# A change to a kernel

A Trainium2 kernel in raw Bass. Each change is traced through the code before it is run; then its result is given, and at the end why.

## The kernel

This version passes the check below. Parts that the changes do not touch are left out, as marked.

~~~python
from contextlib import ExitStack
import concourse.bass as bass
from concourse import mybir
ACT = mybir.ActivationFunctionType
ALU = mybir.AluOpType
AX_X = mybir.AxisListType.X
F32 = mybir.dt.float32
I32 = mybir.dt.int32
ds = bass.ds
P = 128
D = 128
FE = 16
CH = 4
GE = CH * P
W = 64
BT = 4
BN = BT * P
START = 4
PAD_DST = -1000.0
LN_EPS = 1e-5
def done(n):
    return n + 1 + START
def build(nc, x, src, dst, ef, W1, b1, W2, b2, W3, b3, W4, b4, eps, V1, c1, V2, c2, gamma, beta, out):
    N, E = x.shape[0], src.shape[0]
    NG = -(-E // GE)
    NPAIR = NG // 2
    IT = NPAIR // 2
    assert NG % 4 == 0 and N % P and NG > P
    NT = -(-N // P)
    NPAD = NT * P
    NB = NT // BT
    TAIL = NT - NB * BT
    assert TAIL == 1 and NB % 2 == 0
    LAST_ROWS = N - (NT - 1) * P
# ... lines 35 to 38 left out
    A_d = nc.dram_tensor("src_term", (NPAD, D), F32).ap()
    B_d = nc.dram_tensor("dst_term", (NPAD, D), F32).ap()
    x1_d = nc.dram_tensor("layer1_input", (NPAD, D), F32).ap()
    with ExitStack() as ctx:
        def sb(name, shape, dt=F32):
            return ctx.enter_context(nc.sbuf_tensor(name, shape, dt))
        def sem(name):
            return ctx.enter_context(nc.semaphore(name))
# ... lines 47 to 51 left out
        ones = sb("ones", [P, P])
        iota_w = sb("iota_w", [P, W])
        iota_p = sb("iota_p", [P, 1])
        mhalf = sb("mhalf", [P, BT])
# ... lines 56 to 79 left out
        dst_rel = sb("dst_rel", [P, NG * CH])
# ... lines 81 to 84 left out
        node_col = sb("node_col", [P, NPAIR])
        xT = sb("xT", [P, NPAD])
# ... lines 87 to 92 stand in the diff
        idx = sb("idx", [P, 2, 2 * CH], I32)
        gath = sb("gath", [P, 4, CH * D])
        dst_bc = sb("dst_bc", [P, 2, GE], I32)
# ... lines 96 to 111 stand in the diff
        src_in = sem("src_in")
        dst_in = sem("dst_in")
        wef_in = sem("wef_in")
        w_in = sem("w_in")
        x_in = [sem(f"x_in{u}") for u in range(2)]
        A_out = [sem(f"A_out{u}") for u in range(2)]
        B_out = [sem(f"B_out{u}") for u in range(2)]
        gathered0 = [sem(f"gathered0_{s}") for s in range(4)]
        gathered1 = [sem(f"gathered1_{s}") for s in range(4)]
        dst_bc_in = [sem(f"dst_bc_in{u}") for u in range(2)]
        bwin_in = [sem(f"bwin_in{u}") for u in range(2)]
        ef_in = [sem(f"ef_in{u}") for u in range(2)]
# ... lines 124 to 129 stand in the diff
        zeroed = sem("zeroed")
        wef_zero = sem("wef_zero")
        src_prep = sem("src_prep")
        src_turned = sem("src_turned")
        src_ready = sem("src_ready")
        dst_prep = sem("dst_prep")
        dst_turned = sem("dst_turned")
        dst_ready = sem("dst_ready")
        base_turned = sem("base_turned")
        base_ready = sem("base_ready")
# ... lines 140 to 144 left out
        x_turned = counter("x_turned", "pe")
# ... lines 146 to 148 left out
        A_made = counter("A_made", "dve")
        B_made = counter("B_made", "act")
        staged0 = counter("staged0", "dve")
        ohT_made = counter("ohT_made", "dve")
        oh_made = counter("oh_made", "dve")
# ... lines 154 to 156 left out
        pre_made = counter("pre_made", "dve")
        msg_made = counter("msg_made", "act")
        sums_ps = counter("sums_ps", "pe")
        sums_added = counter("sums_added", "dve")
# ... lines 161 to 163 left out
        xb_made = counter("xb_made", "dve")
        v_made = counter("v_made", "dve")
        st_made = counter("st_made", "dve")
        mv_made = counter("mv_made", "dve")
        ve_made = counter("ve_made", "pool")
        rstd_made = counter("rstd_made", "pool")
        x1_made = counter("x1_made", "dve")
        x1_turned = counter("x1_turned", "pe")
        T_init = counter("T_init", "act")
        staged1 = counter("staged1", "dve")
        oh1_made = counter("oh1_made", "dve")
        agg_ps = counter("agg_ps", "pe")
# ... lines 176 to 179 left out
        rb_made = counter("rb_made", "dve")
        r_made = counter("r_made", "dve")
        rst_made = counter("rst_made", "dve")
        rmv_made = counter("rmv_made", "dve")
        rve_made = counter("rve_made", "pool")
        rrstd_made = counter("rrstd_made", "pool")
        rn_made = counter("rn_made", "dve")
        rg_made = counter("rg_made", "pool")
        rh_made = counter("rh_made", "pool")
        y_made = counter("y_made", "dve")
        yst_made = counter("yst_made", "dve")
        ymv_made = counter("ymv_made", "dve")
        yve_made = counter("yve_made", "pool")
        yrstd_made = counter("yrstd_made", "pool")
        o_made = counter("o_made", "dve")
# ... lines 195 to 220 stand in the diff
            return a.rearrange("(n a) -> n a", a=1)
        block = ctx.enter_context(nc.Block())
        @block.sync
        def _(sp):
            start_counters(sp, "sp")
            def load_rows(rows, of, s):
                sp.dma_start(rows[:, 0, :], of[0:P * GE].rearrange("(g e) -> g e", e=GE)).then_inc(s, 16)
                sp.dma_start(rows[0:GT - 1, 1, :],
                             of[P * GE:(NG - 1) * GE].rearrange("(g e) -> g e", e=GE)).then_inc(s, 16)
                sp.dma_start(rows[GT - 1:GT, 1, 0:LAST_E], row(of[(NG - 1) * GE:E])).then_inc(s, 16)
                sp.dma_start(rows[GT - 1:GT, 1, LAST_E:GE], row(of[E - (GE - LAST_E):E])).then_inc(s, 16)
            load_rows(src_rows, src, src_in)
# ... lines 233 to 257 stand in the diff
                    r = h * W + j * FE
                    sp.dma_start(wef[r:r + FE, j * D:(j + 1) * D], W1[2 * D:2 * D + FE, :]).then_inc(wef_in, 16)
# ... lines 260 to 266 stand in the diff
                    if last and h:
                        sp.dma_start(to[:, 0:LAST_E], row(dst[(NG - 1) * GE:E]).to_broadcast([W, LAST_E])) \
                            .then_inc(dst_bc_in[u], 16)
                        rest = GE - LAST_E
                        sp.dma_start(to[:, LAST_E:GE], row(dst[E - rest:E]).to_broadcast([W, rest])) \
                            .then_inc(dst_bc_in[u], 16)
                    else:
                        sp.dma_start(to, row(dst[ds((2 * k + h) * GE, GE)]).to_broadcast([W, GE])) \
                            .then_inc(dst_bc_in[u], 16)
                sp.wait_ge(pre_ps, done(2 * k - 3))
                for h in range(2):
                    at = sp.value_load(base_i[0:1, ds(2 * k + h, 1)], min_val=0, max_val=NPAD - W)
                    sp.dma_start(bwin[h * W:(h + 1) * W, u, :], B_d[ds(at, W), :]).then_inc(bwin_in[u], 16)
                sp.wait_ge(ef_turned, done(k - 2))
                to = ef_s[:, u, :].rearrange("p (h f) -> p h f", h=2)
                if last:
                    e0 = 2 * k * GE
                    sp.dma_start(to[:, 0, :], ef[e0:e0 + GE, :].rearrange("(p j) f -> p (j f)", j=CH)) \
                        .then_inc(ef_in[u], 16)
                    sp.dma_start(to[0:LAST_P, 1, :],
                                 ef[e0 + GE:E, :].rearrange("(p j) f -> p (j f)", j=CH)).then_inc(ef_in[u], 16)
                    sp.dma_start(to[LAST_P:P, 1, :],
                                 ef[0:GE - LAST_E, :].rearrange("(p j) f -> p (j f)", j=CH)) \
                        .then_inc(ef_in[u], 16)
# ... lines 291 to 323 stand in the diff
            g = nc.gpsimd
            g.memset(ident[:, :], 0.0).then_inc(id_zero, 1)
            g.memset(ones[:, :], 1.0)
            g.memset(mhalf[:, :], -0.5)
            g.iota(iota_w[:, :], [[1, W]], base=0, channel_multiplier=0, allow_small_or_imprecise_dtypes=True)
# ... lines 329 to 338 left out
            for u in range(2):
                pool.wait_ge(A_out[u], 16 * SLOT_BLOCKS[u])
            def gather(table, staged, used, gathered, k, u):
                pool.wait_ge(staged, done(k))
                pool.nop(nofuse=True)
                for h in range(2):
                    pool.wait_ge(used, done(2 * k + (h - 4)))
                    pool.nop(nofuse=True)
                    s = 2 * u + h
                    for j in range(CH):
                        g.indirect_dma_start(
# ... lines 350 to 368 stand in the diff
                                gamma_bc[:, :].unsqueeze(1).to_broadcast(bc), ALU.mult).then_inc(rg_made, 1)
# ... lines 370 to 377 stand in the diff
            a = nc.scalar
            for to, of in ((w2[:, :], W2), (w3[:, :, :], W3.rearrange("(h k) n -> k h n", h=2)), (w4[:, :], W4),
                           (v1[:, :], V1), (v2[:, :], V2),
                           (b4_bc[:, :], row(b4).to_broadcast([P, D])), (c2_bc[:, :], row(c2).to_broadcast([P, D])),
                           (gamma_bc[:, :], row(gamma).to_broadcast([P, D])),
                           (beta_bc[:, :], row(beta).to_broadcast([P, D])),
# ... lines 384 to 436 stand in the diff
            mm = nc.tensor.matmul
            def turn_rows(prep, turned):
                pe.wait_ge(prep, 1)
                for q, n in ((0, P), (1, GT)):
                    for j in range(CH):
                        last = nc.tensor.transpose(
                            bank[6 + q][:, j * P:j * P + n],
                            rows_f[0:n, q, :].rearrange("g (p j) -> g j p", j=CH)[:, j, :], ident[0:n, 0:n])
                last.then_inc(turned, 1)
# ... lines 446 to 464 stand in the diff
            mm(bank[0][:, 0:2 * P], ones[:, :], base_diag[:, :, :].rearrange("p q g -> p (q g)"),
               start=True, stop=True).then_inc(base_turned, 1)
            pe.wait_ge(w_in, 16 * 13)
            nc.tensor.transpose(bank[1][:, 0:D], w2[:, :], ident[:, :]).then_inc(w2_turned, 1)
            pe.wait_ge(w2_ready, 1)
            mm(bank[1][:, D:2 * D], w2t[:, :], w3[:, 1, :], start=True, stop=True)
            mm(bank[1][0:1, 2 * D:3 * D], b2_col[:, :], w3[:, 1, :], start=True, stop=True).then_inc(w23_ps, 1)
# ... lines 472 to 529 stand in the diff
                    s = 2 * u + h
                    pe.wait_ge(gathered1[s], 16 * CH * (t + 1))
# ... lines 532 to 547 stand in the diff
                    last = mm(bank[4 + u][:, j * D:(j + 1) * D], hid[:, u, j * P:(j + 1) * P], v2[:, :],
# ... lines 549 to 555 stand in the diff
            ve_ = nc.vector
            def cols_of(q, col, made):
                g0, n = (0, P) if q == 0 else (P, GT - 1)
                ps = bank[6 + q][:, :].rearrange("p (j g) -> p g j", j=CH)
                ve_.tensor_copy(col[:, g0 * CH:(g0 + n) * CH].rearrange("p (g j) -> p g j", j=CH), ps[:, 0:n, :])
                if q:
                    last_p = LAST_P if col is dst_col else P
                    return ve_.tensor_copy(col[0:last_p, (NG - 1) * CH:NG * CH], ps[0:last_p, n, :])
            def to_float(rows, landed, made):
                dve.wait_ge(landed, 16 * 4)
                ve_.tensor_copy(rows_f[:, 0, :], rows[:, 0, :])
                ve_.tensor_copy(rows_f[0:GT, 1, :], rows[0:GT, 1, :]).then_inc(made, 1)
            to_float(src_rows, src_in, src_prep)
            dve.wait_ge(consts, 1)
            dve.wait_ge(src_turned, 1)
# ... lines 571 to 581 stand in the diff
                    last = ve_.tensor_tensor(
                        As[:, u, 2 * q:2 * q + n, :],
# ... lines 584 to 590 stand in the diff
            for u in range(2):
                stage(u, u, staged0)
# ... lines 593 to 596 left out
            ve_.tensor_reduce(lo[:, 0:1], rows_f[:, 0, :], AX_X, ALU.min)
            ve_.tensor_reduce(lo[0:GT, 1:2], rows_f[0:GT, 1, :], AX_X, ALU.min).then_inc(rel_ready, 1)
            dve.wait_ge(rel_ready, 1)
            for q in range(2):
                last = ve_.tensor_scalar(base_diag[:, q, :], ident[:, :], lo[:, q:q + 1], float(NPAD - W),
# ... lines 602 to 617 left out
            for h in range(2):
                r = slice(h * W, (h + 1) * W)
                last = ve_.tensor_scalar(node_col[r, :], by_pair[r, :, h], iota_p[r, :], float(-h * W),
                                         ALU.add, ALU.add)
            last.then_inc(rel_ready, 1)
            dve.wait_ge(w2_turned, 1)
            ve_.tensor_copy(w2t[:, :], bank[1][:, 0:D]).then_inc(w2_ready, 1)
            dve.wait_ge(w23_ps, 1)
            ve_.tensor_copy(w23[:, :], bank[1][:, D:2 * D])
            dve.wait_ge(wef_zero, 1)
# ... lines 628 to 645 stand in the diff
                    dve.wait_ge(gathered0[s], 16 * CH * (t + 1))
                    dve.wait_ge(pre_ps, done(g))
# ... lines 648 to 653 stand in the diff
                    dve.wait_ge(sums_ps, done(g))
                    dve.wait_ge(sums_added, done(g - 1))
# ... lines 656 to 706 stand in the diff
                    dve.wait_ge(agg_ps, done(g))
                    dve.wait_ge(agg_added, done(g - 1))
# ... lines 709 to 733 stand in the diff
def kernel(**inputs):
    import numpy as np
# ... lines 736 to 749 left out
~~~

## The check

Each version is built for the chip and then run in the instruction-level simulator with its race detector on. The run must end, and the outputs must be finite and agree with the reference within bounds. A version can fail by a data race, a semaphore race, a deadlock, NaN or inf, wrong values, a read of memory that it has not written, or a refusal by the build. The simulator fills memory that was never written with NaN and refuses most reads of bytes that still belong to an earlier tile.

## Change 1, to the kernel above

~~~diff
--- before.py
+++ after.py
@@ -87,6 +87,7 @@
         S = sb("S", [P, 2, NPAD])
         T = sb("T", [P, NPAD])
         xs = sb("xs", [P, 2, BT, D])
+        xr = sb("xr", [P, 2, BT, D])
         xTs = sb("xTs", [P, 2, BN])
         As = sb("As", [P, 2, BT, D])
         Bs = sb("Bs", [P, 2, BT, D])
@@ -96,16 +97,17 @@
         bwin = sb("bwin", [P, 2, D])
         ef_s = sb("ef_s", [P, 2, 2 * CH * FE])
         ef_T = sb("ef_T", [P, 2, P])
-        oh = sb("oh", [P, 2, CH, W])
+        oh = sb("oh", [P, 4, CH, W])
         ohT = sb("ohT", [P, 2, GE])
         pre = sb("pre", [P, 2, CH * D])
-        msg = sb("msg", [P, 2, CH * D])
+        msg = sb("msg", [P, 4, CH * D])
         hid = sb("hid", [P, 2, BN])
         v = sb("v", [P, 2, BT, D])
-        st = sb("st", [P, 2, BT, 6])
-        mv = sb("mv", [P, 2, BT, 2])
-        ve = sb("ve", [P, 2, BT])
-        rstd = sb("rstd", [P, 2, BT])
+        y = sb("y", [P, 2, BT, D])
+        st = sb("st", [P, 2, 2, BT, 6])
+        mv = sb("mv", [P, 2, 2, BT, 2])
+        ve = sb("ve", [P, 2, 2, BT])
+        rstd = sb("rstd", [P, 2, 2, BT])
         nrm = sb("nrm", [P, 2, BT, D])
         bank = [ctx.enter_context(nc.psum_tensor(f"bank{i}", [P, 512], F32)) for i in range(8)]
         wab_in = sem("wab_in")
@@ -124,6 +126,7 @@
         x2_in = [sem(f"x2_in{u}") for u in range(2)]
         x1_out = [sem(f"x1_out{u}") for u in range(2)]
         x1_in = [sem(f"x1_in{u}") for u in range(2)]
+        xr_in = [sem(f"xr_in{u}") for u in range(2)]
         y_out = [sem(f"y_out{u}") for u in range(2)]
         id_zero = sem("id_zero")
         consts = sem("consts")
@@ -195,26 +198,37 @@
         def start_counters(eng, name):
             for s in counters.get(name, []):
                 eng.sem_inc(s, START)
-        def blocks(eng, body, peeled=False):
-            if peeled:
-                for u in range(2):
-                    body(u, u, 0, BT)
-            with eng.Fori(int(peeled), NB // 2) as t:
-                for u in range(2):
-                    body(2 * t + u, u, t, BT)
-            body(NB, 0, NB // 2, TAIL)
-        def pairs(eng, body):
-            with eng.Fori(0, IT) as t:
-                for u in range(2):
-                    body(2 * t + u, u, t)
+        def skewed(eng, items, stages, loop_to):
+            reach = max(lag for lag, _ in stages)
+            def step(s, parity, half):
+                for lag, body in stages:
+                    slot = (parity - lag) % 2
+                    if isinstance(s, int):
+                        if 0 <= s - lag < items:
+                            body(s - lag, slot, (s - lag) // 2)
+                    else:
+                        body(2 * half + (parity - lag), slot, half + (parity - lag - slot) // 2)
+            first = 2 + reach + reach % 2
+            for s in range(first):
+                step(s, s % 2, None)
+            with eng.Fori(first // 2, loop_to // 2) as half:
+                for parity in range(2):
+                    step(None, parity, half)
+            for s in range(loop_to, items + reach):
+                step(s, s % 2, None)
+        def blocks(eng, *stages):
+            def sized(body):
+                return lambda b, u, t: body(b, u, t, TAIL if isinstance(b, int) and b == NB else BT)
+            skewed(eng, NB + 1, [(lag, sized(body)) for lag, body in stages], NB)
+        def pairs(eng, *stages):
+            skewed(eng, NPAIR, stages, NPAIR - 2)
+        def is_last(k):
+            return isinstance(k, int) and k == NPAIR - 1
+        def again(t):
+            return not (isinstance(t, int) and t == 0)
         def cols(b, nt):
             return ds(b * BN, nt * P)
         SLOT_BLOCKS = [NB // 2 + 1, NB // 2]
-        x_v = x[0:NB * BN, :].rearrange("(n t p) d -> p n t d", t=BT, p=P)
-        A_v = A_d[0:NB * BN, :].rearrange("(n t p) d -> p n t d", t=BT, p=P)
-        B_v = B_d[0:NB * BN, :].rearrange("(n t p) d -> p n t d", t=BT, p=P)
-        x1_v = x1_d[0:NB * BN, :].rearrange("(n t p) d -> p n t d", t=BT, p=P)
-        o_v = out[0:NB * BN, :].rearrange("(n t p) d -> p n t d", t=BT, p=P)
         def row(a):
             return a.rearrange("(a n) -> a n", a=1)
         def col(a):
@@ -233,25 +247,32 @@
             sp.dma_start(wab[:, 0:D], W1[0:D, :]).then_inc(wab_in, 16)
             sp.dma_start(wab[:, D:2 * D], W1[D:2 * D, :]).then_inc(wab_in, 16)
             sp.dma_start(b1_bc[:, :], row(b1).to_broadcast([P, D])).then_inc(wab_in, 16)
-            for u in range(2):
-                sp.dma_start(xs[:, u, :, :], x_v[:, u, :, :]).then_inc(x_in[u], 16)
             load_rows(dst_rows, dst, dst_in)
-            def store_A(b, u):
-                sp.wait_ge(A_made, done(b))
-                sp.dma_start(A_v[:, ds(b, 1), :, :].rearrange("p a t d -> p (a t) d"),
-                             As[:, u, :, :]).then_inc(A_out[u], 16)
-            with sp.Fori(0, NB // 2 - 1) as t:
+            def load_block(of, to, loaded, read):
+                def body(b, u, t, nt):
+                    sp.wait_ge(read, done(b - 2))
+                    if nt == BT:
+                        sp.dma_start(to[:, u, :, :], of[0:NB * BN, :].rearrange("(n t p) d -> p n t d", t=BT, p=P)
+                                     [:, ds(b, 1), :, :].rearrange("p a t d -> p (a t) d")).then_inc(loaded[u], 16)
+                    else:
+                        sp.dma_start(to[0:LAST_ROWS, u, 0, :], of[NB * BN:N, :]).then_inc(loaded[u], 16)
+                return body
+            def store_block(eng, of, to, stored, made, rows=LAST_ROWS):
+                def body(b, u, t, nt):
+                    eng.wait_ge(made, done(b))
+                    if nt == BT:
+                        eng.dma_start(to[0:NB * BN, :].rearrange("(n t p) d -> p n t d", t=BT, p=P)
+                                      [:, ds(b, 1), :, :].rearrange("p a t d -> p (a t) d"),
+                                      of[:, u, :, :]).then_inc(stored[u], 16)
+                    else:
+                        eng.dma_start(to[NB * BN:NB * BN + rows, :], of[0:rows, u, 0, :]).then_inc(stored[u], 16)
+                return body
+            def landed(stored):
                 for u in range(2):
-                    sp.wait_ge(x_turned, done(2 * t + u))
-                    sp.dma_start(xs[:, u, :, :], x_v[:, ds(2 * t + (2 + u), 1), :, :]
-                                 .rearrange("p a t d -> p (a t) d")).then_inc(x_in[u], 16)
-                    store_A(2 * t + u, u)
-            sp.wait_ge(x_turned, done(NB - 2))
-            sp.dma_start(xs[0:LAST_ROWS, 0, 0, :], x[NB * BN:N, :]).then_inc(x_in[0], 16)
-            store_A(NB - 2, 0)
-            store_A(NB - 1, 1)
-            sp.wait_ge(A_made, done(NB))
-            sp.dma_start(A_d[NB * BN:NPAD, :], As[:, 0, 0, :]).then_inc(A_out[0], 16)
+                    sp.wait_ge(stored[u], 16 * SLOT_BLOCKS[u])
+            blocks(sp, (0, load_block(x, xs, x_in, x_turned)),
+                   (2, store_block(sp, As, A_d, A_out, A_made, P)),
+                   (2, store_block(sp, Bs, B_d, B_out, B_made, P)))
             sp.wait_ge(wef_zero, 1)
             for h in range(2):
                 for j in range(CH):
@@ -260,7 +281,8 @@
             sp.wait_ge(base_ready, 1)
             for u in range(2):
                 sp.wait_ge(B_out[u], 16 * SLOT_BLOCKS[u])
-            def load_pair(k, u, last):
+            def load_pair(k, u, t):
+                last = is_last(k)
                 sp.wait_ge(ohT_made, done(k - 2))
                 for h in range(2):
                     to = dst_bc[h * W:(h + 1) * W, u, :]
@@ -291,33 +313,12 @@
                 else:
                     sp.dma_start(to, ef[ds(2 * k * GE, 2 * GE), :].rearrange("(h p j) f -> p h (j f)", h=2, j=CH)) \
                         .then_inc(ef_in[u], 16)
-            with sp.Fori(0, IT - 1) as t:
-                for u in range(2):
-                    load_pair(2 * t + u, u, False)
-            for u in range(2):
-                load_pair(NPAIR - 2 + u, u, u == 1)
-            def node_blocks(load, loaded, made, store, stored):
-                for u in range(2):
-                    sp.dma_start(xs[:, u, :, :], load[:, u, :, :]).then_inc(loaded[u], 16)
-                def swap(b, u):
-                    sp.wait_ge(made, done(b))
-                    sp.dma_start(store[:, ds(b, 1), :, :].rearrange("p a t d -> p (a t) d"),
-                                 As[:, u, :, :]).then_inc(stored[u], 16)
-                with sp.Fori(0, NB // 2 - 1) as t:
-                    for u in range(2):
-                        swap(2 * t + u, u)
-                        sp.dma_start(xs[:, u, :, :], load[:, ds(2 * t + (2 + u), 1), :, :]
-                                     .rearrange("p a t d -> p (a t) d")).then_inc(loaded[u], 16)
-                swap(NB - 2, 0)
-                tail = load.tensor[NB * BN:N, :]
-                sp.dma_start(xs[0:LAST_ROWS, 0, 0, :], tail).then_inc(loaded[0], 16)
-                swap(NB - 1, 1)
-                sp.wait_ge(made, done(NB))
-                sp.dma_start(store.tensor[NB * BN:N, :], As[0:LAST_ROWS, 0, 0, :]).then_inc(stored[0], 16)
-                for u in range(2):
-                    sp.wait_ge(stored[u], 16 * SLOT_BLOCKS[u])
-            node_blocks(x_v, x2_in, x1_made, x1_v, x1_out)
-            node_blocks(x1_v, x1_in, o_made, o_v, y_out)
+            pairs(sp, (0, load_pair))
+            blocks(sp, (0, load_block(x, xs, x2_in, xb_made)), (3, store_block(sp, As, x1_d, x1_out, x1_made)))
+            landed(x1_out)
+            blocks(sp, (0, load_block(x1_d, xs, x1_in, rb_made)), (1, load_block(x1_d, xr, xr_in, y_made)),
+                   (3, store_block(sp, As, out, y_out, o_made)))
+            landed(y_out)
         @block.gpsimd
         def _(pool):
             start_counters(pool, "pool")
@@ -350,19 +351,18 @@
                             out=gath[:, s, j * D:(j + 1) * D], out_offset=None, in_=table[0:N, :],
                             in_offset=bass.IndirectOffsetOnAxis(ap=idx[:, u, h * CH + j:h * CH + j + 1], axis=0),
                         ).then_inc(gathered[s], 16)
-            pairs(pool, lambda k, u, t: gather(A_d, staged0, pre_made, gathered0, k, u))
-            def inv_std(b, u, nt, stats, plus_eps, made):
+            pairs(pool, (0, lambda k, u, t: gather(A_d, staged0, pre_made, gathered0, k, u)))
+            def inv_std(b, u, nt, n, stats, plus_eps, made):
                 pool.wait_ge(stats, done(b))
                 pool.nop(nofuse=True)
-                g.tensor_scalar_add(ve[:, u, 0:nt], mv[:, u, 0:nt, 1], LN_EPS).then_inc(plus_eps, 1)
+                g.tensor_scalar_add(ve[:, n, u, 0:nt], mv[:, n, u, 0:nt, 1], LN_EPS).then_inc(plus_eps, 1)
                 pool.wait_ge(plus_eps, done(b))
-                g.tensor_tensor(rstd[:, u, 0:nt], ve[:, u, 0:nt], mhalf[:, 0:nt], ALU.pow).then_inc(made, 1)
-            blocks(pool, lambda b, u, t, nt: inv_std(b, u, nt, mv_made, ve_made, rstd_made))
+                g.tensor_tensor(rstd[:, n, u, 0:nt], ve[:, n, u, 0:nt], mhalf[:, 0:nt], ALU.pow).then_inc(made, 1)
+            blocks(pool, (0, lambda b, u, t, nt: inv_std(b, u, nt, 0, mv_made, ve_made, rstd_made)))
             for u in range(2):
                 pool.wait_ge(x1_out[u], 16 * SLOT_BLOCKS[u])
-            pairs(pool, lambda k, u, t: gather(x1_d, staged1, agg_ps, gathered1, k, u))
+            pairs(pool, (0, lambda k, u, t: gather(x1_d, staged1, agg_ps, gathered1, k, u)))
             def affine(b, u, t, nt):
-                inv_std(b, u, nt, rmv_made, rve_made, rrstd_made)
                 pool.wait_ge(rn_made, done(b))
                 bc = [P, nt, D]
                 g.tensor_tensor(nrm[:, u, 0:nt, :], nrm[:, u, 0:nt, :],
@@ -370,8 +370,8 @@
                 pool.wait_ge(rg_made, done(b))
                 g.tensor_tensor(nrm[:, u, 0:nt, :], nrm[:, u, 0:nt, :],
                                 beta_bc[:, :].unsqueeze(1).to_broadcast(bc), ALU.add).then_inc(rh_made, 1)
-                inv_std(b, u, nt, ymv_made, yve_made, yrstd_made)
-            blocks(pool, affine)
+            blocks(pool, (0, lambda b, u, t, nt: inv_std(b, u, nt, 0, rmv_made, rve_made, rrstd_made)),
+                   (1, affine), (2, lambda b, u, t, nt: inv_std(b, u, nt, 1, ymv_made, yve_made, yrstd_made)))
         @block.scalar
         def _(act):
             start_counters(act, "act")
@@ -384,53 +384,50 @@
                            (b2_col[:, :], col(b2)), (b3_col[:, :], col(b3)), (c1_col[:, :], col(c1)),
                            (one_eps[:, :], row(eps).to_broadcast([P, 1]))):
                 act.dma_start(to, of).then_inc(w_in, 16)
-            def terms(b, u, t, nt):
+            def keep_xT(b, u, t, nt):
                 act.wait_ge(x_turned, done(b))
                 act.wait_ge(ab_ps, done(b - 2))
                 act.wait_ge(xT_kept, done(b - 2))
                 a.copy(xTs[:, u, 0:nt * P], bank[u][:, 0:nt * P]).then_inc(xTs_made, 1)
+            def keep_B(b, u, t, nt):
                 act.wait_ge(A_made, done(b))
-                if not (isinstance(t, int) and t == 0):
+                if again(t):
                     act.wait_ge(B_out[u], 16 * t)
                 for q in range(-(-nt // 2)):
                     n = min(2, nt - 2 * q)
                     last = a.copy(Bs[:, u, 2 * q:2 * q + n, :],
                                   bank[2 + 2 * u + q][:, :].rearrange("p (t d) -> p t d", t=2)[:, 0:n, D:])
                 last.then_inc(B_made, 1)
-                act.wait_ge(B_made, done(b))
-                if nt == BT:
-                    store = B_v[:, ds(b, 1), :, :].rearrange("p a t d -> p (a t) d")
-                    act.dma_start(store, Bs[:, u, :, :]).then_inc(B_out[u], 16)
-                else:
-                    act.dma_start(B_d[NB * BN:NPAD, :], Bs[:, u, 0, :]).then_inc(B_out[u], 16)
-            blocks(act, terms, peeled=True)
-            def messages(k, u, t):
+            blocks(act, (0, keep_xT), (1, keep_B))
+            def edge_features(k, u, t):
                 act.wait_ge(ef_turned, done(k))
                 act.wait_ge(pre_ps, done(2 * k - 3))
                 a.copy(ef_T[:, u, :], bank[4][:, 0:P]).then_inc(efT_made, 1)
+            def messages(k, u, t):
                 for h in range(2):
                     g = 2 * k + h
                     act.wait_ge(pre_made, done(g))
-                    act.wait_ge(sums_ps, done(g - 2))
-                    a.activation(msg[:, h, :], pre[:, h, :], ACT.Silu).then_inc(msg_made, 1)
-            pairs(act, messages)
+                    act.wait_ge(sums_ps, done(g - 4))
+                    a.activation(msg[:, 2 * u + h, :], pre[:, h, :], ACT.Silu).then_inc(msg_made, 1)
+            pairs(act, (0, edge_features), (1, messages))
             act.wait_ge(w_in, 16 * 13)
-            def update(b, u, t, nt):
+            def hidden0(b, u, t, nt):
                 act.wait_ge(upd_ps, done(b))
                 act.wait_ge(hnew_ps, done(b - 2))
                 a.activation(hid[:, u, 0:nt * P], bank[u][:, 0:nt * P], ACT.Silu,
                              bias=b3_col[:, :]).then_inc(hid_made, 1)
+            def start_T(b, u, t, nt):
                 act.wait_ge(x1_turned, done(b))
                 a.activation(T[:, cols(b, nt)], bank[4 + u][:, 0:nt * P], ACT.Copy,
                              scale=one_eps[:, :]).then_inc(T_init, 1)
             act.wait_ge(dst_ready, 3)
-            blocks(act, update)
-            def hidden(b, u, t, nt):
+            blocks(act, (0, hidden0), (3, start_T))
+            def hidden1(b, u, t, nt):
                 act.wait_ge(z_ps, done(b))
                 act.wait_ge(r_ps, done(b - 2))
                 a.activation(hid[:, u, 0:nt * P], bank[u][:, 0:nt * P], ACT.Relu,
                              bias=c1_col[:, :]).then_inc(z_made, 1)
-            blocks(act, hidden)
+            blocks(act, (0, hidden1))
         @block.tensor
         def _(pe):
             start_counters(pe, "pe")
@@ -446,19 +443,20 @@
             pe.wait_ge(consts, 1)
             turn_rows(src_prep, src_turned)
             pe.wait_ge(wab_in, 16 * 3)
-            def terms(b, u, t, nt):
+            def turn_x(b, u, t, nt):
                 pe.wait_ge(x_in[u], 16 * (t + 1))
                 pe.wait_ge(xTs_made, done(b - 2))
                 for j in range(nt):
                     last = nc.tensor.transpose(bank[u][:, j * P:(j + 1) * P], xs[:, u, j, :], ident[:, :])
                 last.then_inc(x_turned, 1)
+            def terms(b, u, t, nt):
                 pe.wait_ge(xTs_made, done(b))
                 pe.wait_ge(B_made, done(b - 2))
                 for j in range(nt):
                     last = mm(bank[2 + 2 * u + j // 2][:, (j % 2) * 2 * D:(j % 2 + 1) * 2 * D],
                               xTs[:, u, j * P:(j + 1) * P], wab[:, :], start=True, stop=True)
                 last.then_inc(ab_ps, 1)
-            blocks(pe, terms)
+            blocks(pe, (0, turn_x), (1, terms))
             pe.wait_ge(src_ready, 1)
             turn_rows(dst_prep, dst_turned)
             pe.wait_ge(dst_ready, 1)
@@ -472,58 +470,57 @@
             pe.wait_ge(w23_ready, 1)
             pe.wait_ge(B_made, done(NB))
             pe.wait_ge(wef_in, 16 * 2 * CH)
-            def edges0(k, u, ef_count, dst_count):
-                pe.wait_ge(ef_in[u], ef_count)
+            def turn_ef(k, u, t):
+                pe.wait_ge(ef_in[u], 16 * (t + 1) if not is_last(k) else 16 * (t + 3))
                 pe.wait_ge(efT_made, done(k - 1))
                 nc.tensor.transpose(bank[4][:, 0:P], ef_s[:, u, :], ident[:, :]).then_inc(ef_turned, 1)
+            def pre_sums(k, u, t):
                 pe.wait_ge(efT_made, done(k))
-                pe.wait_ge(bwin_in[u], dst_count)
+                pe.wait_ge(bwin_in[u], 32 * (t + 1))
                 pe.wait_ge(ohT_made, done(k))
                 for h in range(2):
-                    g = 2 * k + h
                     r = slice(h * W, (h + 1) * W)
-                    pe.wait_ge(pre_made, done(g - 2))
+                    pe.wait_ge(pre_made, done(2 * k + h - 2))
                     mm(bank[h][:, :], ef_T[r, u, :], wef[r, :], start=True, stop=False)
                     ohj = ohT[r, u, :].rearrange("n (p j) -> n j p", j=CH)
                     for j in range(CH):
                         last = mm(bank[h][:, j * D:(j + 1) * D], ohj[:, j, :], bwin[r, u, :],
                                   start=False, stop=j == CH - 1)
                     last.then_inc(pre_ps, 1)
-                for h in range(2):
-                    g = 2 * k + h
-                    pe.wait_ge(msg_made, done(g))
-                    pe.wait_ge(sums_added, done(g - 2))
-                    for lhs, a0 in ((None, 0), (ones, 1)):
+            def message_sums(k, u, t):
+                for h in range(2):
+                    s = 2 * u + h
+                    pe.wait_ge(msg_made, done(2 * k + h))
+                    pe.wait_ge(sums_added, done(2 * k + h - 2))
+                    for a in range(2):
                         for j in range(CH):
-                            w = ones[:, :] if lhs is ones else msg[:, h, j * D:(j + 1) * D]
-                            last = mm(bank[2 + h][:, a0 * W:(a0 + 1) * W], w, oh[:, h, j, :],
+                            w = ones[:, :] if a else msg[:, s, j * D:(j + 1) * D]
+                            last = mm(bank[2 + h][:, a * W:(a + 1) * W], w, oh[:, s, j, :],
                                       start=j == 0, stop=j == CH - 1)
                     last.then_inc(sums_ps, 1)
-            with pe.Fori(0, IT - 1) as t:
-                for u in range(2):
-                    edges0(2 * t + u, u, 16 * (t + 1), 32 * (t + 1))
-            edges0(NPAIR - 2, 0, 16 * IT, 32 * IT)
-            edges0(NPAIR - 1, 1, 16 * (IT + 2), 32 * IT)
+            pairs(pe, (0, turn_ef), (1, pre_sums), (2, message_sums))
             pe.wait_ge(sums_added, done(NG - 1))
             pe.wait_ge(xT_kept, done(NB))
-            def update(b, u, t, nt):
+            def hidden0(b, u, t, nt):
                 n = nt * P
                 pe.wait_ge(hid_made, done(b - 2))
                 mm(bank[u][:, 0:n], w3[:, 0, :], xT[:, cols(b, nt)], start=True, stop=False)
                 mm(bank[u][:, 0:n], w23[:, :], S[:, 0, cols(b, nt)], start=False, stop=False)
                 mm(bank[u][:, 0:n], cdeg[:, :], S[:, 1, cols(b, nt)], start=False, stop=True).then_inc(upd_ps, 1)
+            def out0(b, u, t, nt):
                 pe.wait_ge(hid_made, done(b))
                 pe.wait_ge(v_made, done(b - 2))
                 for j in range(nt):
                     last = mm(bank[2 + u][:, j * D:(j + 1) * D], hid[:, u, j * P:(j + 1) * P], w4[:, :],
                               start=True, stop=True)
                 last.then_inc(hnew_ps, 1)
+            def turn_x1(b, u, t, nt):
                 pe.wait_ge(x1_made, done(b))
                 pe.wait_ge(T_init, done(b - 2))
                 for j in range(nt):
                     last = nc.tensor.transpose(bank[4 + u][:, j * P:(j + 1) * P], As[:, u, j, :], ident[:, :])
                 last.then_inc(x1_turned, 1)
-            blocks(pe, update)
+            blocks(pe, (3, turn_x1), (1, out0), (0, hidden0))
             def edges1(k, u, t):
                 for h in range(2):
                     g = 2 * k + h
@@ -532,16 +529,17 @@
                     pe.wait_ge(oh1_made, done(g))
                     pe.wait_ge(agg_added, done(g - 2))
                     for j in range(CH):
-                        last = mm(bank[2 + h][:, 0:W], gath[:, s, j * D:(j + 1) * D], oh[:, h, j, :],
+                        last = mm(bank[2 + h][:, 0:W], gath[:, s, j * D:(j + 1) * D], oh[:, s, j, :],
                                   start=j == 0, stop=j == CH - 1)
                     last.then_inc(agg_ps, 1)
             pe.wait_ge(v_made, done(NB))
-            pairs(pe, edges1)
+            pairs(pe, (0, edges1))
             pe.wait_ge(agg_added, done(NG - 1))
-            def layer1(b, u, t, nt):
+            def hidden1(b, u, t, nt):
                 n = nt * P
                 pe.wait_ge(z_made, done(b - 2))
                 mm(bank[u][:, 0:n], v1[:, :], T[:, cols(b, nt)], start=True, stop=True).then_inc(z_ps, 1)
+            def out1(b, u, t, nt):
                 pe.wait_ge(z_made, done(b))
                 pe.wait_ge(r_made, done(b - 2))
                 for j in range(nt):
@@ -549,7 +547,7 @@
                               start=True, stop=True)
                 last.then_inc(r_ps, 1)
             pe.wait_ge(T_init, done(NB))
-            blocks(pe, layer1)
+            blocks(pe, (1, out1), (0, hidden1))
         @block.vector
         def _(dve):
             start_counters(dve, "dve")
@@ -571,11 +569,12 @@
             cols_of(0, src_col, None)
             cols_of(1, src_col, None).then_inc(src_ready, 1)
             dve.wait_ge(wab_in, 16 * 3)
-            def terms(b, u, t, nt):
+            def keep_xT(b, u, t, nt):
                 dve.wait_ge(xTs_made, done(b))
                 ve_.tensor_copy(xT[:, cols(b, nt)], xTs[:, u, 0:nt * P]).then_inc(xT_kept, 1)
+            def keep_A(b, u, t, nt):
                 dve.wait_ge(ab_ps, done(b))
-                if not (isinstance(t, int) and t == 0):
+                if again(t):
                     dve.wait_ge(A_out[u], 16 * t)
                 for q in range(-(-nt // 2)):
                     n = min(2, nt - 2 * q)
@@ -584,7 +583,7 @@
                         bank[2 + 2 * u + q][:, :].rearrange("p (t d) -> p t d", t=2)[:, 0:n, 0:D],
                         b1_bc[:, :].unsqueeze(1).to_broadcast([P, n, D]), ALU.add)
                 last.then_inc(A_made, 1)
-            blocks(dve, terms, peeled=True)
+            blocks(dve, (0, keep_xT), (1, keep_A))
             def stage(k, u, staged):
                 ve_.tensor_copy(idx[:, u, :], src_col[:, ds(k * (2 * CH), 2 * CH)]).then_inc(staged, 1)
             dve.wait_ge(src_ready, 1)
@@ -628,18 +627,19 @@
             ve_.tensor_copy(cdeg[0:1, :], bank[1][0:1, 2 * D:3 * D]).then_inc(w23_ready, 1)
             dve.wait_ge(rel_ready, 2)
             dve.wait_ge(zeroed, 1)
-            def one_hot(g, h, read, made):
-                dve.wait_ge(read, done(g - 2))
-                ve_.tensor_tensor(oh[:, h, :, :], iota_w[:, :].unsqueeze(1).to_broadcast([P, CH, W]),
-                                  dst_rel[:, ds(g * CH, CH)].unsqueeze(2).to_broadcast([P, CH, W]),
-                                  ALU.is_equal).then_inc(made, 1)
-            def edges0(k, u, t, dst_count):
-                dve.wait_ge(dst_bc_in[u], dst_count)
+            def one_hots(k, u, read, made):
+                for h in range(2):
+                    g = 2 * k + h
+                    dve.wait_ge(read, done(g - 4))
+                    ve_.tensor_tensor(oh[:, 2 * u + h, :, :], iota_w[:, :].unsqueeze(1).to_broadcast([P, CH, W]),
+                                      dst_rel[:, ds(g * CH, CH)].unsqueeze(2).to_broadcast([P, CH, W]),
+                                      ALU.is_equal).then_inc(made, 1)
+            def windows(k, u, t):
+                dve.wait_ge(dst_bc_in[u], 32 * (t + 1) if not is_last(k) else 32 * (t + 1) + 16)
                 dve.wait_ge(pre_ps, done(2 * k - 3))
                 ve_.tensor_scalar(ohT[:, u, :], dst_bc[:, u, :], node_col[:, ds(k, 1)], None,
                                   ALU.is_equal).then_inc(ohT_made, 1)
-                for h in range(2):
-                    one_hot(2 * k + h, h, sums_ps, oh_made)
+            def source_terms(k, u, t):
                 for h in range(2):
                     g = 2 * k + h
                     s = 2 * u + h
@@ -648,6 +648,7 @@
                     dve.wait_ge(msg_made, done(g - 2))
                     ve_.tensor_tensor(pre[:, h, :], bank[h][:, :], gath[:, s, :], ALU.add).then_inc(pre_made, 1)
                 stage(k + 2, u, staged0)
+            def add_sums(k, u, t):
                 for h in range(2):
                     g = 2 * k + h
                     at = dve.value_load(base_i[0:1, ds(g, 1)], min_val=0, max_val=NPAD - W)
@@ -656,51 +657,48 @@
                     ve_.tensor_tensor(S[:, :, ds(at, W)], S[:, :, ds(at, W)],
                                       bank[2 + h][:, 0:2 * W].rearrange("p (a w) -> p a w", a=2),
                                       ALU.add).then_inc(sums_added, 1)
-            with dve.Fori(0, IT - 1) as t:
-                for u in range(2):
-                    edges0(2 * t + u, u, t, 32 * (t + 1))
-            edges0(NPAIR - 2, 0, IT - 1, 32 * IT)
-            edges0(NPAIR - 1, 1, IT - 1, 16 * (2 * IT + 1))
+            pairs(dve, (1, source_terms), (0, windows), (0, lambda k, u, t: one_hots(k, u, sums_ps, oh_made)),
+                  (2, add_sums))
             dve.wait_ge(w_in, 16 * 13)
-            def stats(b, nt, u, of, read, raw, made):
+            def stats(b, nt, u, n, of, read, raw, made):
                 dve.wait_ge(read, done(b))
                 for j in range(nt):
-                    last = ve_.bn_stats(st[:, u, j, :], of[:, u, j, :])
+                    last = ve_.bn_stats(st[:, n, u, j, :], of[:, u, j, :])
                 last.then_inc(raw, 1)
                 dve.wait_ge(raw, done(b))
                 dve.nop(nofuse=True)
                 for j in range(nt):
-                    last = ve_.bn_aggr(mv[:, u, j, :], st[:, u, j, :])
+                    last = ve_.bn_aggr(mv[:, n, u, j, :], st[:, n, u, j, :])
                 last.then_inc(made, 1)
-            def normalise(b, nt, u, to, of, inv, made):
+            def normalise(b, nt, u, n, to, of, inv, made):
                 dve.wait_ge(inv, done(b))
                 for j in range(nt):
-                    last = ve_.tensor_scalar(to[:, u, j, :], of[:, u, j, :], mv[:, u, j, 0:1], rstd[:, u, j:j + 1],
-                                             ALU.subtract, ALU.mult)
+                    last = ve_.tensor_scalar(to[:, u, j, :], of[:, u, j, :], mv[:, n, u, j, 0:1],
+                                             rstd[:, n, u, j:j + 1], ALU.subtract, ALU.mult)
                 last.then_inc(made, 1)
-            def update(b, u, t, nt):
+            def skip0(b, u, t, nt):
                 dve.wait_ge(x2_in[u], 16 * (t + 1))
                 bc = b4_bc[:, :].unsqueeze(1).to_broadcast([P, nt, D])
                 ve_.scalar_tensor_tensor(out=v[:, u, 0:nt, :], in0=xs[:, u, 0:nt, :], scalar=2.0, in1=bc,
                                          op0=ALU.mult, op1=ALU.add).then_inc(xb_made, 1)
+            def rows0(b, u, t, nt):
                 dve.wait_ge(xb_made, done(b))
                 dve.wait_ge(hnew_ps, done(b))
                 ve_.tensor_tensor(v[:, u, 0:nt, :], bank[2 + u][:, 0:nt * D].rearrange("p (t d) -> p t d", d=D),
                                   v[:, u, 0:nt, :], ALU.add).then_inc(v_made, 1)
-                stats(b, nt, u, v, v_made, st_made, mv_made)
-                if not (isinstance(t, int) and t == 0):
+                stats(b, nt, u, 0, v, v_made, st_made, mv_made)
+            def norm0(b, u, t, nt):
+                if again(t):
                     dve.wait_ge(x1_out[u], 16 * t)
                 dve.wait_ge(x1_turned, done(b - 2))
-                normalise(b, nt, u, As, v, rstd_made, x1_made)
+                normalise(b, nt, u, 0, As, v, rstd_made, x1_made)
             for u in range(2):
                 dve.wait_ge(A_out[u], 16 * SLOT_BLOCKS[u])
-            blocks(dve, update, peeled=True)
+            blocks(dve, (2, norm0), (1, rows0), (0, skip0))
             for u in range(2):
                 stage(u, u, staged1)
             dve.wait_ge(T_init, done(NB))
-            def edges1(k, u, t):
-                for h in range(2):
-                    one_hot(2 * k + h, h, agg_ps, oh1_made)
+            def add_neighbours(k, u, t):
                 for h in range(2):
                     g = 2 * k + h
                     at = dve.value_load(base_i[0:1, ds(g, 1)], min_val=0, max_val=NPAD - W)
@@ -709,25 +707,30 @@
                     ve_.tensor_tensor(T[:, ds(at, W)], T[:, ds(at, W)], bank[2 + h][:, 0:W],
                                       ALU.add).then_inc(agg_added, 1)
                 stage(k + 2, u, staged1)
-            pairs(dve, edges1)
-            def layer1(b, u, t, nt):
+            pairs(dve, (0, lambda k, u, t: one_hots(k, u, agg_ps, oh1_made)), (0, add_neighbours))
+            def skip1(b, u, t, nt):
                 dve.wait_ge(x1_in[u], 16 * (t + 1))
                 bc = c2_bc[:, :].unsqueeze(1).to_broadcast([P, nt, D])
                 ve_.tensor_tensor(v[:, u, 0:nt, :], xs[:, u, 0:nt, :], bc, ALU.add).then_inc(rb_made, 1)
+            def rows1(b, u, t, nt):
                 dve.wait_ge(rb_made, done(b))
                 dve.wait_ge(r_ps, done(b))
                 ve_.tensor_tensor(v[:, u, 0:nt, :], bank[4 + u][:, 0:nt * D].rearrange("p (t d) -> p t d", d=D),
                                   v[:, u, 0:nt, :], ALU.add).then_inc(r_made, 1)
-                stats(b, nt, u, v, r_made, rst_made, rmv_made)
-                normalise(b, nt, u, nrm, v, rrstd_made, rn_made)
+                stats(b, nt, u, 0, v, r_made, rst_made, rmv_made)
+            def norm1(b, u, t, nt):
+                normalise(b, nt, u, 0, nrm, v, rrstd_made, rn_made)
+            def rows2(b, u, t, nt):
+                dve.wait_ge(xr_in[u], 16 * (t + 1))
                 dve.wait_ge(rh_made, done(b))
-                ve_.scalar_tensor_tensor(out=v[:, u, 0:nt, :], in0=nrm[:, u, 0:nt, :], scalar=0.0,
-                                         in1=xs[:, u, 0:nt, :], op0=ALU.max, op1=ALU.add).then_inc(y_made, 1)
-                stats(b, nt, u, v, y_made, yst_made, ymv_made)
-                if not (isinstance(t, int) and t == 0):
+                ve_.scalar_tensor_tensor(out=y[:, u, 0:nt, :], in0=nrm[:, u, 0:nt, :], scalar=0.0,
+                                         in1=xr[:, u, 0:nt, :], op0=ALU.max, op1=ALU.add).then_inc(y_made, 1)
+                stats(b, nt, u, 1, y, y_made, yst_made, ymv_made)
+            def norm2(b, u, t, nt):
+                if again(t):
                     dve.wait_ge(y_out[u], 16 * t)
-                normalise(b, nt, u, As, v, yrstd_made, o_made)
-            blocks(dve, layer1, peeled=True)
+                normalise(b, nt, u, 1, As, y, yrstd_made, o_made)
+            blocks(dve, (3, norm2), (2, rows2), (1, norm1), (0, skip1), (0, rows1))
 _INS = ['x', 'src', 'dst', 'edge_attr_16', 'L0_gnn_W1', 'L0_gnn_b1', 'L0_gnn_W2', 'L0_gnn_b2', 'L0_gnn_W3',
         'L0_gnn_b3', 'L0_gnn_W4', 'L0_gnn_b4', 'L1_gnn_eps', 'L1_gnn_W1', 'L1_gnn_b1', 'L1_gnn_W2', 'L1_gnn_b2',
         'L1_gnn_gamma', 'L1_gnn_beta']
~~~

### Trace

1. The diff in order.
 - Buffers: new `xr` and `y`; `oh` and `msg` go from 2 to 4 slots; `st`, `mv`, `ve`, `rstd` gain an axis `n`; new semaphores `xr_in`.
 - Helpers: `skewed` replaces the loops of `blocks` and `pairs`; `is_last` and `again` added; the view names `x_v`, `A_v`, `B_v`, `x1_v`, `o_v` go.
 - sync: `load_block`, `store_block`, `landed`; B stores move here from scalar; `xr` is loaded.
 - gpsimd: `inv_std` takes `n`; `affine` split into three stages.
 - scalar, tensor, vector: most bodies split into lagged stages; `oh`/`msg` indexed by `2 * u + h`.

2. Does `skewed` visit each item once, with the right slot? For reach 2, `first = 4`; steps 0 to 3 are unrolled, `Fori(2, loop_to // 2)` covers steps 4 to `loop_to - 1`, and the rest are unrolled. `NPAIR - 2` and `NB` are even. With parity 0, lag 1: slot 1, item `2*half - 1`, `t = half - 1`, which equals item // 2. With parity 1, lag 3: slot 0, item `2*half - 2`, `t = half - 1`. In the loop the item is at least 2, so `again` may treat a dynamic `t` as nonzero. The tail `b == NB` first occurs at step NB, outside the loop, as an int, so `sized` and `is_last` see it. The scheme needs `first < loop_to`: NB, which is even, at least 8 for reach 3. The value of NB is not printed; this stays a small open risk.

3. Phase one, A and B terms. SP at step s loads x(s) after `x_turned, done(b - 2)` and stores A(s-2), B(s-2). A(s-2) needs the vector engine's step s-1, which needs `ab_ps` from PE's step s-1, which needs x(s-1), already issued. No cycle. `As` is rewritten after `A_out[u], 16 * t`, t being the earlier stores of that slot; `Bs` likewise through `B_out`. Banks `2+2u` and `3+2u` are rewritten after `B_made(b-2)`, which follows `A_made(b-2)`. The tail stores 128 rows of A and B into padded tables, as before; final counts match `SLOT_BLOCKS`.

4. Edge layer 0, orders per step s. PE: turn_ef(s), pre_sums(s-1), message_sums(s-2). Scalar: edge_features(s), messages(s-1). Vector: source_terms(s-1), windows(s), one_hots(s), add_sums(s-2).
 Is there a deadlock? `one_hots(s)` waits `sums_ps` of pair s-2, PE's last stage in step s. Before it, PE needs `efT_made(s-1)`, `ohT_made(s-1)` and `pre_made` of pair s-2, all from step s-1, and `sums_added` of pair s-3, also step s-1. `msg_made` of pair s-2 comes from scalar's step s-1. `source_terms(s-1)` waits `pre_ps` of pair s-1, in the middle of PE's step s. All point backwards.

5. Slots of that layer. `msg[2u+h]` is rewritten after `sums_ps, done(g - 4)`; `oh` after `read, done(g - 4)`: four groups, four slots. `pre[:, h]` keeps `msg_made(g-2)`. `ef_T[u]`, `ohT[u]` and `bwin[u]` wait `pre_ps(2k-3)`, the second group of pair k-2. `bank[4]` is rewritten after `efT_made(k-1)`, although `turn_ef` now runs a pair ahead.
 PE does not wait on `oh_made`. Is `oh(k)` written before `message_sums(k)`? `one_hots(k)` issues at step k and `source_terms(k)` at step k+1 on the same queue, which the Trainium skill describes as strict FIFO. The increment of `pre_made(k)` passes through scalar to `msg_made`; moreover `source_terms(k)` depends on waits made after the one-hot. Queue order alone is not a claim on completion, so another link is worth having: the vector instruction between, a held flush between ops, is stated by the skill as a start-to-start gap where the next op does not start until the pipe empties. The earlier one-hot has therefore left the pipe before `pre` finishes.

6. Counts. Last pair: `16 * (t + 3)` with `t = IT - 1` gives `16*(IT+2)`, and SP issues IT-1 loads plus three. `dst_bc_in` gives `32*IT + 16`: IT-1 pairs of 32 and a last of 48. `bwin_in` stays 32 per pair. `done(g - 4)` at g = 0 is 1, below START, so it opens at once. Each DMA semaphore's slot is reloaded only after its reader's counter, so fills do not mix.

7. Layer 0 update. Vector: norm0(s-2), rows0(s-1), skip0(s). `skip0(s)` overwrites the slot of `v` that norm0(s-2) reads. Is that closed? `rows0(s-1)` lies between and contains `dve.wait_ge(raw, done(b))` on a later vector instruction, so the read is behind it. `mv[0,u]` is rewritten at rows0(b), step b+1, after norm0(b-2) at step b, which waited `rstd_made(b-2)`. `rstd` is rewritten only after `mv_made(b)`.
 norm0(s-2) waits `x1_turned(s-4)`, PE's step s-1, whose first stage needs `x1_made(s-4)` from step s-2. It also waits `x1_out` for s-4, SP's step s-1. rows0(s-1) needs `hnew_ps(s-1)` from PE's step s, behind turn_x1(s-3), whose `x1_made` is from step s-1. `T_init(s-5)` is from scalar's step s-2. No cycle.

8. Layer 1 edges. `one_hots(k)` waits `agg_ps(g-4)`; PE waits `oh1_made` and `agg_added(g-2)`. First writes of `oh` follow the vector's own `sums_ps` waits. This closes.

9. Layer 1 blocks. Vector: norm2(s-3), rows2(s-2), norm1(s-1), skip1(s), rows1(s). Pool: inv r(s), affine(s-1), inv y(s-2). norm2(s-3) needs Pool's step s-1, whose needs are `rmv(s-1)`, `rn(s-2)`, `ymv(s-3)`, all vector step s-1. rows2(s-2) needs `rh_made(s-2)`, also Pool step s-1. rows1(s) needs out1(s), PE's step s+1, which needs only `z_made(s)` and `r_made(s-2)`.
 `nrm[u]`: rows2(b-2) reads at step b, norm1(b) writes at b+1. `y[u]` and `mv[:, 1, u]`: norm2(b-2) reads at step b+1, rows2(b) writes at b+2.
 Who writes `xr`? SP at lag 1, after `y_made(b-2)`, with x1 data already on DRAM after `landed(x1_out)`. Rows past LAST_ROWS of the tail hold block NB-2, so no unwritten bytes. First norm2 into `As`: `x1_in` is issued after `landed(x1_out)`, and `T_init(NB)` covers PE's read.

10. Phase borders. After phase one `bank[0]`, `bank[1]` reuse follows `xTs_made`, at the later borders `w23_ready`, `sums_added(NG-1)` and `T_init(NB)`; banks 2 to 5 follow `B_made(NB)`, `sums_added(NG-1)`, `v_made(NB)`, `T_init(NB)`. `xs` is reloaded after SP's waits on stored results of its last reader.

11. Build side. Growth is about 14 KiB per partition; the total cannot be formed since declarations are left out. Compute operands keep their engines; Pool's are in SBUF only. More unrolled `value_load` calls are the remaining doubt.

12. The riskiest new access is the early rewrite of `v` by `skip0`, closed by `dve.wait_ge(raw, done(b))` in the stage between. No fault was found; the unseen NB, space and registers leave some doubt. The forecast is a pass.

Verdict before the run: it passes the check (chance of passing: 83 in 100).

### Result

The version passed the check.

## Why change 1 passed

A near version deadlocked:

~~~text
DeadlockException: Deadlock detected!
simulate(): machine quiescent with 26 timeline(s) still parked — deadlock:
  Core 0: DVE waits for PL, PL waits for DVE.
  The program has branches, so an instruction said to be still to come may never run.
  Core 0: DVE is stuck at I-3506 (TensorScalarPtr, kernel.py:744): rh_made (Sem193) is 4 and must be >= 5. PL I-1000 (TensorTensor, kernel.py:384) would add
~~~

From that version to this one (the hunks that bear on the fault; 5 others are left out):

~~~diff
--- before.py
+++ after.py
@@ -311,26 +315,9 @@
                         .then_inc(ef_in[u], 16)
             pairs(sp, (0, load_pair))
-            def node_blocks(load, loaded, made, store, stored):
-                for u in range(2):
-                    sp.dma_start(xs[:, u, :, :], load[:, u, :, :]).then_inc(loaded[u], 16)
-                def swap(b, u):
-                    sp.wait_ge(made, done(b))
-                    sp.dma_start(store[:, ds(b, 1), :, :].rearrange("p a t d -> p (a t) d"),
-                                 As[:, u, :, :]).then_inc(stored[u], 16)
-                with sp.Fori(0, NB // 2 - 1) as t:
-                    for u in range(2):
-                        swap(2 * t + u, u)
-                        sp.dma_start(xs[:, u, :, :], load[:, ds(2 * t + (2 + u), 1), :, :]
-                                     .rearrange("p a t d -> p (a t) d")).then_inc(loaded[u], 16)
-                swap(NB - 2, 0)
-                tail = load.tensor[NB * BN:N, :]
-                sp.dma_start(xs[0:LAST_ROWS, 0, 0, :], tail).then_inc(loaded[0], 16)
-                swap(NB - 1, 1)
-                sp.wait_ge(made, done(NB))
-                sp.dma_start(store.tensor[NB * BN:N, :], As[0:LAST_ROWS, 0, 0, :]).then_inc(stored[0], 16)
-                for u in range(2):
-                    sp.wait_ge(stored[u], 16 * SLOT_BLOCKS[u])
-            node_blocks(x_v, x2_in, x1_made, x1_v, x1_out)
-            node_blocks(x1_v, x1_in, o_made, o_v, y_out)
+            blocks(sp, (0, load_block(x, xs, x2_in, xb_made)), (3, store_block(sp, As, x1_d, x1_out, x1_made)))
+            landed(x1_out)
+            blocks(sp, (0, load_block(x1_d, xs, x1_in, rb_made)), (1, load_block(x1_d, xr, xr_in, y_made)),
+                   (3, store_block(sp, As, out, y_out, o_made)))
+            landed(y_out)
         @block.gpsimd
         def _(pool):
@@ -385,5 +372,5 @@
                                 beta_bc[:, :].unsqueeze(1).to_broadcast(bc), ALU.add).then_inc(rh_made, 1)
             blocks(pool, (0, lambda b, u, t, nt: inv_std(b, u, nt, 0, rmv_made, rve_made, rrstd_made)),
-                   (1, affine), (1, lambda b, u, t, nt: inv_std(b, u, nt, 1, ymv_made, yve_made, yrstd_made)))
+                   (1, affine), (2, lambda b, u, t, nt: inv_std(b, u, nt, 1, ymv_made, yve_made, yrstd_made)))
         @block.scalar
         def _(act):
@@ -741,7 +722,8 @@
                 normalise(b, nt, u, 0, nrm, v, rrstd_made, rn_made)
             def rows2(b, u, t, nt):
+                dve.wait_ge(xr_in[u], 16 * (t + 1))
                 dve.wait_ge(rh_made, done(b))
                 ve_.scalar_tensor_tensor(out=y[:, u, 0:nt, :], in0=nrm[:, u, 0:nt, :], scalar=0.0,
-                                         in1=xs[:, u, 0:nt, :], op0=ALU.max, op1=ALU.add).then_inc(y_made, 1)
+                                         in1=xr[:, u, 0:nt, :], op0=ALU.max, op1=ALU.add).then_inc(y_made, 1)
                 stats(b, nt, u, 1, y, y_made, yst_made, ymv_made)
             def norm2(b, u, t, nt):
@@ -749,5 +731,5 @@
                     dve.wait_ge(y_out[u], 16 * t)
                 normalise(b, nt, u, 1, As, y, yrstd_made, o_made)
-            blocks(dve, (2, norm2), (1, norm1), (1, rows2), (0, skip1), (0, rows1))
+            blocks(dve, (3, norm2), (2, rows2), (1, norm1), (0, skip1), (0, rows1))
 _INS = ['x', 'src', 'dst', 'edge_attr_16', 'L0_gnn_W1', 'L0_gnn_b1', 'L0_gnn_W2', 'L0_gnn_b2', 'L0_gnn_W3',
         'L0_gnn_b3', 'L0_gnn_W4', 'L0_gnn_b4', 'L1_gnn_eps', 'L1_gnn_W1', 'L1_gnn_b1', 'L1_gnn_W2', 'L1_gnn_b2',
~~~

The likeliest break was the Vector and Pool queues of the last phase waiting on each other. The near version shows it. There DVE ran `(1, norm1), (1, rows2), (0, skip1), (0, rows1)`, so in step 1 `rows2` of block 0 preceded `rows1` of block 1. Pool ran `inv_std` for `rmv_made` at lag 0 before `affine` at lag 1, so its step 1 first needed `rmv_made` of block 1, made by that later `rows1`.

The message fits: `rh_made` is 4 and must be at least 5, which is `done(0)`, and Pool's TensorTensor that would raise it is still to come. It does not name Pool's wait; by the code it is likely `rmv_made` at `done(1)`, or 6.

The passing line is `blocks(dve, (3, norm2), (2, rows2), (1, norm1), (0, skip1), (0, rows1))`. `rows2` of block 0 now runs in step 2, after `rows1` of block 1, so Pool reaches `affine`. `norm2` at lag 3 follows Pool's second `inv_std` at lag 2.

The later `rows2` reads `xr`, so `xs` can be reloaded on `rb_made` instead of the late `o_made`. The rule, from the code: no wait may need work that another queue reaches only behind a wait on something this queue issues later.

On a chip. No chip run of this version is shown, and a pass in the simulator leaves that open.

The trace in hindsight. The forecast was right. Step 9 decided it: `rows2(s-2)` needs `rh_made` from Pool's step s-1, whose needs it places in "vector step s-1". Its indices recount correctly.

Step 5 reaches a sound end on too weak a ground in "The earlier one-hot has therefore left the pipe": the skill's Vector page calls that gap not a data-visibility fence, and says that an op which is not held starts earlier. What the page measures as enough, for a read by the same engine, is one intervening Vector op; the first `source_terms` op always lies between a pair's last one-hot and the `pre` whose `msg_made` admits its read.

Step 12 named the rewrite of `v` as riskiest; the near run points to the `rh_made` wait. The pass settles the doubts in steps 2 and 11 over NB, left out, and space, for the simulator's build.

To carry over. When loop bodies are split into lagged stages over several in-order queues, write each queue's order per step and check that no wait needs work that another queue reaches only behind a wait on something this queue issues later.
